# Transformer block: causal linear attention, then top-two mixture-of-experts feed-forward layer

A Trainium2 kernel in raw Bass, and a series of changes to it. Each change is traced through the code, then its result is given.

The kernel handles 16 sequences of 256 tokens, two 128-row tiles each, with one instruction stream per engine and counting semaphores between the streams. In the attention loop PE forms prefix sums of key-value products in PSUM banks 0 to 3 (`prefix`) and of keys in bank 4 (`prefix_denominators`), VectorE multiplies, reduces and divides them (`multiply`, `reduce`, `quotient`), and ScalarE copies results out of banks 6 and 7 and applies the second layer norm. Small VectorE operands such as `rd`, `ps_iota` and `ps_br` are PSUM pieces handed out by `scratch`, and `link` makes VectorE wait on `chain` after each dependent instruction. The router chooses two experts per token in five groups of sequences; indirect DMAs scatter the rows to `x_rows`, blocks of 256 slots pass through the experts, and `mix` adds the weighted results.

## The inputs

The reference program's inputs, by name, type and shape:

~~~text
L0_attn_x: float32 [16, 256, 128]
L0_attn_W_attn: float32 [128, 384]
L0_attn_b_attn: float32 [384]
L0_attn_W_proj: float32 [128, 128]
L0_attn_b_proj: float32 [128]
L0_ffn_W1: float32 [8, 128, 512]
L0_ffn_b1: float32 [8, 512]
L0_ffn_W2: float32 [8, 512, 128]
L0_ffn_b2: float32 [8, 128]
L0_ffn_Wr: float32 [128, 8]
L0_ffn_br: float32 [8]
~~~

## The kernel

This version passes the check below. Parts that the changes do not touch are left out, as marked.

~~~python
import math
from contextlib import ExitStack
import concourse.bass as bass
from concourse import mybir
F32 = mybir.dt.float32
F16 = mybir.dt.float16
BF16 = mybir.dt.bfloat16
I32 = mybir.dt.int32
ALU = mybir.AluOpType
ACT = mybir.ActivationFunctionType
AX = mybir.AxisListType
def block_kernel(nc, x_d, wqkv_d, bqkv_d, wproj_d, bproj_d, w1_d, b1_d, w2_d, b2_d, wr_d, br_d, out_d):
    P = 128
    SEQS, T, D = x_d.shape
    NT = SEQS * T // P
    U = SEQS
    TPU = T // P
    H, DH = 16, D // 16
    E, _, HID = w1_d.shape
    HC = HID // P
    LN_EPS, DEN_EPS = 1e-5, 1e-6
    LN_TILES = [0, 2, 8, 16, 24, 32]
    LOADS = len(LN_TILES) - 1
    assert TPU == 2 and D == P and U == 16
    NPL = DH + 1
    PLB = DH // 2
    KVN = DH * D
    X_SCALE = 2.0 ** 4
    W_TOP = 2.0 ** 9
    H_TOP = 2.0 ** 14
    PIECES = 3
    AHEAD = 4
    TOP = 2
    GPB = 2
    SLOTS = GPB * P
    NBLK = TOP * NT // GPB + E - 1
    REGION = NT * P
    ROW = D + 2
    YROWS = TOP * NT * P
    GROUPS = [3, 4, 3, 3, 3]
    NG = len(GROUPS)
    G_U0 = [sum(GROUPS[:g]) for g in range(NG)]
    G_LAST = [G_U0[g] + GROUPS[g] - 1 for g in range(NG)]
    assert sum(GROUPS) == U
    ended_by = {G_LAST[g]: g for g in range(NG)}
    in_group = [g for g in range(NG) for _ in range(GROUPS[g])]
    FIRST = 3
    T1 = TPU * sum(GROUPS[:FIRST])
    WIDE = max(GROUPS) * TPU * E
    LOGIT, RANK, COUNT, TABLE = 0, WIDE, 2 * WIDE, 2 * WIDE + E
    N1 = (TOP * T1 * P - E * (SLOTS - 1) + SLOTS - 1) // SLOTS
    N2 = NBLK - N1
    assert N1 >= 12 and FIRST == NG - 2
    SPREAD = 6
    EARLY_Y = 2
    part_of = [0 if t < T1 else 1 for t in range(NT)]
    SCATTERS = 2 * NT
    CASTS = {**{s: (3, 3) for s in range(2, 7)}, 7: (2, 0)}
    LOWS = {3: 3, 4: 3, 5: 3, 6: 3, 7: 3, 8: 1}
    KV_AT = {0: 6, 2: 7, **{s: s + 4 for s in range(4, 12)}}
    KV_BEFORE = 6
    X_AT = {8: 3, 9: 4, 10: 4, 11: 5, 12: 7, 13: 5, 14: 6, 15: 6}
    assert sum(a + b for a, b in CASTS.values()) == 2 * sum(LOWS.values()) == 4 * E
    WARM_TURNS = 22
    MAX_AT = [0, 0, 0, 1, 0, 0, 1, 1, 1, 1, 1, 1, 1, 1, 2, 2]
    XG = 6
    HB = 3
    YG = 16
    Y_LOADS = 8
    TPY = NT // Y_LOADS
    xv = x_d.rearrange("s (a p) d -> p (s a) d", p=P)
    ov = out_d.rearrange("s (a p) d -> p (s a) d", p=P)
    x_rows = nc.dram_tensor("x_rows", [E * REGION + SLOTS, ROW], F32).ap()
    y_rows = nc.dram_tensor("y_rows", [YROWS + NBLK * SLOTS + 1, D], F32).ap()
    b2_parts = nc.dram_tensor("b2_parts", [3, E, D], BF16).ap()
    yv = y_rows[0:YROWS, :].rearrange("(p t c) d -> p t c d", p=P, c=TOP)
    with ExitStack() as ctx:
        def sb(name, shape, dt=F32):
            return ctx.enter_context(nc.sbuf_tensor(name, shape, dt))
        def sem(name):
            return ctx.enter_context(nc.semaphore(name))
        ps = ctx.enter_context(nc.psum_tensor("ps", [P, 8, 512], F32))
# ... lines 83 to 163 left out
        yid = sb("yid", [P, NBLK, GPB], I32)
        wf = wraw[:, :].rearrange("p (w n) -> p w n", w=2)
        wf2 = wf[:, 1].rearrange("p (n d) -> p n d", d=D)
        w2p = w2[:, :, :, :, :].rearrange("p e c w d -> p (e c) w d")
        e_s = work[:, 0:2 * TPU * 2 * D].rearrange("p (b t d) -> p b t d", b=2, t=TPU)
        xn1 = work[:, 4 * TPU * D:(4 + AHEAD) * TPU * D].rearrange("p (b t d) -> p b t d", b=AHEAD, t=TPU)
        m_s = work[:, :].rearrange("p (a n) -> p a n", a=TPU)
        rows_h = rows[:, :, 0:D].bitcast(F16)
        in_scratch = [0]
        def scratch(*shape):
            n = math.prod(shape)
            in_scratch[0] += n
            assert in_scratch[0] <= 512
            piece = ps[:, 5, in_scratch[0] - n:in_scratch[0]]
            names = "abcd"[:len(shape)]
            sides = dict(zip(names, shape))
            return piece.rearrange(f"p ({' '.join(names)}) -> p {' '.join(names)}", **sides)
        MOST = max(GROUPS) * TPU
        rd = scratch(TPU, H)
        ps_iota = scratch(E)
        ps_br = scratch(E)
        ps_lg = scratch(MOST, E)
        ps_others = scratch(MOST, E)
        ps_second = scratch(MOST, E)
        def kv_home(u):
            if u in (2, 3):
                half = rows[:, (u - 2) * NT // 2:(u - 1) * NT // 2, :].rearrange("p t w -> p (t w)")
            elif u in (4, 5):
                half = w2[:, (u - 4) * E // 2:(u - 3) * E // 2].rearrange("p e c w d -> p (e c w d)").bitcast(F32)
            elif u >= 8 and u % 4 < 2:
                half = wf[:, 0, u % 2 * E // 2 * HID:(u % 2 + 1) * E // 2 * HID]
            else:
                return kvt[:, u % 2]
            return half[:, 0:TPU * KVN].rearrange("p (a n) -> p a n", a=TPU)
        def kv_before(u):
            return u - 6 if u < 8 else u - 4
        def places(region):
            at = [0]
            def place(n, dt=F32):
                words = n if dt in (F32, I32) else n // 2
                at[0] += words
                assert at[0] <= region.shape[1]
                piece = region[:, at[0] - words:at[0]]
                return piece if dt == F32 else piece.bitcast(dt)
            return place
# ... lines 209 to 261 left out
        den_pfx_done = sem("den_pfx_done")
        y_done = sem("y_done")
        yT_done = sem("yT_done")
        yT_out = sem("yT_out")
        proj_done = sem("proj_done")
        x2_done = sem("x2_done")
        mean_done = sem("mean_done")
        squares_done = sem("squares_done")
        var_done = sem("var_done")
        rstd2_done = sem("rstd2_done")
        shift2_done = sem("shift2_done")
        xs_done = sem("xs_done")
        xh_done = sem("xh_done")
        xl_done = sem("xl_done")
        x2T_done = sem("x2T_done")
        x2T_out = sem("x2T_out")
        lg_done = sem("lg_done")
        lg_out = sem("lg_out")
        picked_done = sem("picked_done")
        rank_done = sem("rank_done")
        rank_out = sem("rank_out")
        pos_done = sem("pos_done")
        x_scattered = [[sem(f"x_scattered{i}_{c}") for c in range(TOP)] for i in range(2)]
        cnt_done = sem("cnt_done")
        cnt_out = sem("cnt_out")
        diag_done = sem("diag_done")
        spread_done = sem("spread_done")
# ... lines 289 to 308 left out
        block = ctx.enter_context(nc.Block())
        def tiles(t, u):
            return t[:, u * TPU:(u + 1) * TPU]
        loaded_with = [g for g in range(LOADS) for _ in range(LN_TILES[g], LN_TILES[g + 1], TPU)]
        def tiles_of(g):
            return slice(G_U0[g] * TPU, (G_LAST[g] + 1) * TPU)
        def group_tiles(g):
            return GROUPS[g] * TPU
        def slots_of(g):
            first = G_U0[g] * TPU + g
            return slice(first, first + group_tiles(g) + 1)
        def routed(g, at, n):
            if g > FIRST or g == FIRST and at >= RANK:
                return ps[:, 6, at:at + n]
            return ps[:, 7, T + at:T + at + n]
        @block.sync
        def _(sp):
# ... lines 326 to 345 left out
            for n in range(NBLK):
                b = n % XG
                if n in (0, N1):
                    i = 0 if n == 0 else 1
                    sp.wait_ge(table_done, 2 * (i + 1))
                    for c in range(TOP):
                        sp.wait_ge(x_scattered[i][c], 16 * (NT - T1 if i else T1))
                sp.load(regs[b:b + 1], table_i[0:1, 0, n:n + 1])
                row = sp.snap(regs[b], min_val=0, max_val=E * REGION)
# ... lines 355 to 357 left out
                rows_of_block = x_rows[bass.ds(row, SLOTS), :]
                sp.dma_start_transpose(xgT[:, b], rows_of_block[:, 0:D].bitcast(F16)).then_inc(x_turned[b], 16)
                sp.dma_start(ids[:, b], rows_of_block[:, D:ROW].rearrange("(g p) w -> p g w", p=P)).then_inc(ids_in[b], 16)
            for b in range(YG):
# ... lines 362 to 371 left out
        def _(pool):
# ... lines 373 to 375 left out
            nc.gpsimd.memset(neg1[:], -1.0).then_inc(const_done, 1)
            nc.gpsimd.memset(den_eps[:], DEN_EPS).then_inc(const_done, 1)
            nc.gpsimd.memset(ln_eps[:], LN_EPS / X_SCALE ** 2).then_inc(const_done, 1)
            nc.gpsimd.memset(ones_b[:], 1.0).then_inc(const_done, 1)
# ... lines 380 to 412 left out
            pool.wait_ge(late_done, 9)
            nc.gpsimd.tensor_scalar(iota8[:], iota[:], float(-E), None, ALU.add).then_inc(late_done, 1)
            nc.gpsimd.tensor_scalar(base_h[:, :, :], iota[0:1, :].unsqueeze(1).broadcast_to([1, max(GROUPS) * TPU, E]),
                                    float(REGION), None, ALU.mult).then_inc(late_done, 1)
            nc.gpsimd.iota(ints[:, :], [[TOP, NT]], base=0, channel_multiplier=TOP * NT).then_inc(late_done, 1)
            nc.gpsimd.iota(slot_i[:, :, :], [[SLOTS, N2], [P, GPB]], base=0, channel_multiplier=1).then_inc(late_done, 1)
            pool.wait_ge(late_done, 13)
            nc.gpsimd.tensor_copy(slot_f[:, :], slot_i[:, 0, :]).then_inc(late_done, 1)
            nc.gpsimd.tensor_scalar(spare[:, :, :], slot_i[:, :, :], float(YROWS + N1 * SLOTS), None, ALU.add).then_inc(late_done, 1)
            def token_ids():
                pool.wait_ge(late_done, 15)
                pool.wait_ge(pfx_done, 4 * TPU)
                nc.gpsimd.tensor_copy(rows[:, :, D], ints[:, :]).then_inc(ids_done, 1)
            def kv_products(u):
# ... lines 427 to 432 left out
                for a in range(TPU):
# ... lines 434 to 436 left out
                    nc.gpsimd.tensor_tensor(kv_home(u)[:, a].rearrange("p (j h i) -> p j h i", j=DH, i=DH),
                                            k.unsqueeze(1).broadcast_to([P, DH, H, DH]),
                                            vt.unsqueeze(3).broadcast_to([P, DH, H, DH]), ALU.mult).then_inc(kv_done, 1)
            def weights_low(n):
                e = n % E
# ... lines 442 to 447 left out
            def power_2(u):
                pool.wait_ge(var_done, u + 1)
                nc.gpsimd.tensor_tensor(tiles(rstd[:, 1], u), tiles(var, u), tiles(neghalf, u), ALU.pow).then_inc(rstd2_done, 1)
            def scatter_x(n):
                t, c = n // TOP, n % TOP
                g = in_group[t // TPU]
                pool.wait_ge(ids_done, 1)
                pool.wait_ge(pos_done, g + 1)
                pool.wait_ge(xl_done, t // TPU + 1)
                nc.gpsimd.indirect_dma_start(out=x_rows, out_offset=bass.IndirectOffsetOnAxis(ap=pos_i[:, c, t:t + 1], axis=0),
                                             in_=rows[:, t, :], in_offset=None).then_inc(x_scattered[part_of[t]][c], 16)
            layer_norm_1(3)
            layer_norm_1(4)
# ... lines 461 to 506 left out
        def _(act):
# ... lines 508 to 533 left out
            for u in range(U):
# ... lines 535 to 537 left out
                if u == U - 4:
                    act.wait_ge(b1T_done, 1)
                    nc.scalar.activation(b1T[:, :], ps[:, 6, 0:E * HC], ACT.Copy).then_inc(b1T_out, 1)
            def cast_weights(k):
                n, scaled = k // 2, k % 2
# ... lines 543 to 547 left out
                else:
                    act.wait_ge(pfx_done, (5 + e // (E // 2)) * TPU)
                    raw, high = wf2[:, e * HC:(e + 1) * HC], w2p[:, e * HC:(e + 1) * HC, 0]
                    scale = sc[:, 13:14]
                nc.scalar.activation(raw if scaled else high, raw, ACT.Copy, scale=scale).then_inc(wcast_done, 1)
            def copy_yT(u):
                act.wait_ge(yT_done, u + 1)
                if u >= 2:
                    act.wait_ge(proj_done, u - 1)
                nc.scalar.activation(xT_s[:, u % 2, :], ps[:, 6, 0:T], ACT.Copy).then_inc(yT_out, 1)
            def copy_x2(u):
                act.wait_ge(proj_done, u + 1)
                for a in range(TPU):
                    t = u * TPU + a
                    ins = nc.scalar.activation(x[:, t], ps[:, 7, a * P:(a + 1) * P], ACT.Copy, accum_out=sums[:, t:t + 1])
                ins.then_inc(x2_done, 1)
            def statistics(u):
                act.wait_ge(x2_done, u + 1)
                nc.scalar.activation(tiles(mean, u), tiles(sums, u), ACT.Copy, scale=-1.0 / D).then_inc(mean_done, 1)
                act.wait_ge(mean_done, u + 1)
                for a in range(TPU):
# ... lines 569 to 575 left out
            def norm_2(u):
                act.wait_ge(rstd2_done, u + 1)
                for a in range(TPU):
                    t = u * TPU + a
                    ins = nc.scalar.activation(shift[:, 1, t:t + 1], rstd[:, 1, t:t + 1], ACT.Copy, scale=mean[:, t:t + 1])
                ins.then_inc(shift2_done, 1)
                act.wait_ge(shift2_done, u + 1)
                if u >= 4:
                    act.wait_ge(xl_done, u - 3)
                    act.wait_ge(x2T_done, u - 3)
                for a in range(TPU):
                    t = u * TPU + a
                    ins = nc.scalar.activation(xs[:, u % 4, a], x[:, t], ACT.Identity, bias=shift[:, 1, t:t + 1],
                                               scale=rstd[:, 1, t:t + 1])
                ins.then_inc(xs_done, 1)
                act.wait_ge(xs_done, u + 1)
                nc.scalar.activation(tiles(rows_h, u)[:, :, 0:D], xs[:, u % 4], ACT.Copy).then_inc(xh_done, 1)
            def copy_x2T(u):
                act.wait_ge(x2T_done, u + 1)
                if u >= 3:
                    act.wait_ge(lg_done, u - 2)
                nc.scalar.activation(xsT[:, u % 3, :], ps[:, 6, T:2 * T], ACT.Copy).then_inc(x2T_out, 1)
            def copy_logits(g):
                act.wait_ge(lg_done, G_LAST[g] + 1)
                nc.scalar.activation(lg[:, tiles_of(g), :],
                                     routed(g, LOGIT, group_tiles(g) * E).rearrange("p (t e) -> p t e", e=E),
                                     ACT.Copy).then_inc(lg_out, 1)
            cast = 0
            for s in range(U):
                if s >= 3:
# ... lines 606 to 615 left out
                if s == 1:
                    act.wait_ge(scale_done, 1)
                    nc.scalar.activation(b1s[:], b1T[:], ACT.Copy, scale=sc[:, 17:18]).then_inc(b1s_done, 1)
                if s >= 2:
                    norm_2(s - 2)
# ... lines 621 to 624 left out
            def hidden(n):
                if n in (0, N1):
                    act.wait_ge(b1s_done, 1)
                    act.wait_ge(table_done, 4 if n else 2)
                act.load(regs[n % 2:n % 2 + 1], table_i[0:1, 1, n:n + 1])
                e = act.snap(regs[n % 2], min_val=0, max_val=E - 1)
# ... lines 631 to 640 left out
                nc.scalar.activation(hh[:, n % HB, 2:HC].rearrange("p c n -> p (c n)"), ps[:, 2 * (n % HB) + 1, :],
                                     ACT.Copy).then_inc(hi2_done, 1)
            def copy_y(n):
                act.wait_ge(down_done, n + 1)
                if n >= YG:
                    act.wait_ge(y_scattered[n % YG], 16 * GPB * ((n - YG) // YG + 1))
                nc.scalar.activation(ysb[:, n % YG], ps[:, 7, 0:GPB * D].rearrange("p (g d) -> p g d", g=GPB),
                                     ACT.Copy).then_inc(y_out, 1)
            statistics(U - 1)
            copy_x2T(U - 3)
# ... lines 651 to 664 left out
            for t in range(NT):
                act.wait_ge(y_in[t // TPY], 16)
                nc.scalar.activation(yg[:, t, 0], yg[:, t, 0], ACT.Copy, scale=r1[:, 2, t:t + 1]).then_inc(first_done, 1)
        @block.vector
        def _(dve):
            count = {"chain": 0}
            def link(ins):
                count["chain"] += 1
                ins.then_inc(chain, 1)
                dve.wait_ge(chain, count["chain"])
# ... lines 675 to 683 left out
            def variance(t0, t1, scale):
                return nc.vector.tensor_scalar(lnt[:, 4, t0:t1], lnt[:, 6, t0:t1], LN_EPS, scale, ALU.add, ALU.mult)
            def stats(t0, t1):
                for t in range(t0, t1):
                    nc.vector.bn_stats(st[:, t, :], x[:, t, :]).then_inc(bn_done, 1)
            def group_moments(g):
                dve.wait_ge(bn_done, LN_TILES[g + 1])
                moments(LN_TILES[g], LN_TILES[g + 1], -1.0)
                variance(LN_TILES[g], LN_TILES[g + 1], 1.0).then_inc(stats_done, 1)
            def copy_xT(u):
                dve.wait_ge(xT_done, u + 1)
                if u >= 2:
                    dve.wait_ge(qkv_done, u - 1)
                nc.vector.tensor_copy(xT_s[:, u % 2, :], ps[:, u % 2, 0:T]).then_inc(xT_out, 1)
            def phi(u):
                par = u % 2
                dve.wait_ge(exp_done, u + 1)
                nc.vector.scalar_tensor_tensor(out=tiles(qk, u).rearrange("p a d -> p (a d)"),
                                               in0=e_s[:, par].rearrange("p t d -> p (t d)"), scalar=1.0,
                                               in1=ps[:, 2 + par, :], op0=ALU.min, op1=ALU.max).then_inc(phi_done, 1)
            def weights_max(e, w):
                nc.vector.tensor_reduce(wm[:, w, e:e + 1], wf[:, w, e * HID:(e + 1) * HID], AX.X, ALU.max,
                                        apply_absolute_value=True).then_inc(chain, 1)
                count["chain"] += 1
# ... lines 708 to 715 left out
            def bias_pieces(out, cols):
                twice = lambda a: a[:, cols].unsqueeze(1).broadcast_to([PIECES, TPU, cols.stop - cols.start])
                nc.vector.scalar_tensor_tensor(out=out[0:PIECES], in0=twice(bias_next), scalar=less[:, 1:2], in1=twice(bias_rest),
                                               op0=ALU.mult, op1=ALU.add).then_inc(bias_done, 1)
            def maxima(n0, n1):
                for n in range(n0, n1):
                    dve.wait_ge((w1_in, w2_in)[n // E], 16)
                    weights_max(n % E, n // E)
# ... lines 724 to 748 left out
            def maxima_over_columns():
                dve.wait_ge(b1T_out, 1)
                nc.vector.tensor_reduce(sc[:, 2:3], b1T[:, :], AX.X, ALU.max, apply_absolute_value=True).then_inc(wmax_done, 1)
                dve.wait_ge(chain, count["chain"])
                nc.vector.tensor_reduce(sc[:, 0:2], wm[:, :, :], AX.X, ALU.max).then_inc(wmax_done, 1)
            def maxima_over_partitions():
                dve.wait_ge(maxT_done, 1)
                nc.vector.tensor_reduce(max3[:, :], ps[0:3, 6, T:T + P], AX.X, ALU.max).then_inc(max3_done, 1)
            def scales():
                i32 = lambda a, b: sc[:, a:b].bitcast(I32)
                EXPONENT = 0x7F800000
                link(nc.vector.tensor_scalar(sc[:, 8:10], sc[:, 4:6], 1e-18, None, ALU.max))
                link(nc.vector.tensor_scalar(i32(10, 12), i32(8, 10), EXPONENT, None, ALU.bitwise_and))
                link(nc.vector.scalar_tensor_tensor(out=sc[:, 14:15], in0=sc[:, 10:11], scalar=2.0 * D, in1=sc[:, 6:7],
                                                    op0=ALU.mult, op1=ALU.add))
                link(nc.vector.tensor_scalar(i32(15, 16), i32(14, 15), EXPONENT, None, ALU.bitwise_and))
                link(nc.vector.reciprocal(sc[:, 16:17], sc[:, 15:16]))
                link(nc.vector.reciprocal(sc[:, 9:10], sc[:, 11:12]))
                link(nc.vector.tensor_scalar(sc[:, 13:14], sc[:, 9:10], W_TOP, None, ALU.mult))
                link(nc.vector.tensor_scalar(sc[:, 17:18], sc[:, 16:17], H_TOP, None, ALU.mult))
                link(nc.vector.tensor_scalar(sc[:, 12:13], sc[:, 17:18], 1.0 / X_SCALE, None, ALU.mult))
                nc.vector.tensor_copy(sc[:, 18:19], sc[:, 12:13]).then_inc(scale_done, 1)
            def bias_scales():
                link(nc.vector.tensor_tensor(sc[:, 19:20], sc[:, 17:18], sc[:, 13:14], ALU.mult))
                link(nc.vector.reciprocal(sc[:, 20:21], sc[:, 19:20]))
                dve.wait_ge(small_in[6], 16)
                link(nc.vector.tensor_scalar(b2s[:, :], b2r[:, :], sc[0:E, 19:20], None, ALU.mult))
                link(nc.vector.tensor_copy(b2hml[:, 0], b2s[:, :]))
                link(nc.vector.tensor_tensor(b2f[:, :], b2s[:, :], b2hml[:, 0], ALU.subtract))
                link(nc.vector.tensor_copy(b2hml[:, 1], b2f[:, :]))
                nc.vector.tensor_tensor(b2hml[:, 2], b2f[:, :], b2hml[:, 1], ALU.subtract).then_inc(b2_done, 1)
                dve.wait_ge(small_in[4], 16)
                link(nc.vector.tensor_scalar(br_s[:, :], br[:, :], X_SCALE, None, ALU.mult))
                link(nc.vector.tensor_copy(ps_br, br_s[:, :]))
                link(nc.vector.tensor_copy(ps_iota, iota8[:, :]))
            def multiply(s, a):
                t = s * TPU + a
                dve.wait_ge(pfx_done, t + 1)
                if s >= 1:
                    dve.wait_ge(red_done, t - TPU + 1)
                q = qk[:, t, 0:D].unsqueeze(1).unsqueeze(1).broadcast_to([P, 2, PLB, D])
                nc.vector.tensor_tensor(m_s[:, a, 0:DH * D].rearrange("p (b j n) -> p b j n", b=2, j=PLB),
                                        ps[:, 2 * a:2 * a + 2, :].rearrange("p b (j n) -> p b j n", j=PLB),
                                        q, ALU.mult).then_inc(m_done, 1)
            def multiply_denominators(s):
                dve.wait_ge(den_pfx_done, s + 1)
                nc.vector.tensor_tensor(m_s[:, :, DH * D:NPL * D], ps[:, 4, 0:TPU * D].rearrange("p (a n) -> p a n", a=TPU),
                                        tiles(qk, s)[:, :, 0:D], ALU.mult).then_inc(m_done, 1)
            def reduce(s, a):
                dve.wait_ge(m_done, 3 * s + 3)
                nc.vector.tensor_reduce(nd[:, s % 2, a, :], m_s[:, a].rearrange("p (n i) -> p n i", i=DH), AX.X,
                                        ALU.add).then_inc(red_done, 1)
            def quotient(s):
                par = s % 2
                dve.wait_ge(red_done, (s + 1) * TPU)
                ndp = nd[:, par].rearrange("p a (j h) -> p a j h", j=NPL)
                link(nc.vector.tensor_scalar(rd, ndp[:, :, DH, :], DEN_EPS, None, ALU.add))
                link(nc.vector.reciprocal(rd, rd))
                if s >= 2:
                    dve.wait_ge(yT_done, s - 1)
                nc.vector.tensor_tensor(y_s[:, par].rearrange("p a (h j) -> p a j h", j=DH), ndp[:, :, 0:DH, :],
                                        rd.unsqueeze(2).broadcast_to([P, TPU, DH, H]), ALU.mult).then_inc(y_done, 1)
            def split_low(u):
                dve.wait_ge(xh_done, u + 1)
                nc.vector.tensor_tensor(tiles(rows_h, u)[:, :, D:2 * D], xs[:, u % 4], tiles(rows_h, u)[:, :, 0:D],
                                        ALU.subtract).then_inc(xl_done, 1)
            def places_of(g):
                n, gt = group_tiles(g), tiles_of(g)
                if g < NG - 1:
                    return ps_lg[:, 0:n], ps_others[:, 0:n], ps_second[:, 0:n], ps_br, ps_iota
                return lg[:, gt], r8[:, 1, 0:n], hot[:, 1, gt], br_s[:, :], iota8[:, :]
            def top(g, values, best, where):
                n = group_tiles(g)
                iota_t = places_of(g)[4].unsqueeze(1).broadcast_to([P, n, E])
                link(nc.vector.tensor_reduce(best, values, AX.X, ALU.max))
                link(nc.vector.tensor_tensor(r8[:, 0, 0:n], values, best.unsqueeze(2).broadcast_to([P, n, E]), ALU.is_equal))
                link(nc.vector.tensor_tensor(r8[:, 2, 0:n], iota_t, r8[:, 0, 0:n], ALU.mult))
                link(nc.vector.tensor_reduce(where, r8[:, 2, 0:n], AX.X, ALU.min))
            def one_hot(g, where, out):
                n = group_tiles(g)
                iota_t = places_of(g)[4].unsqueeze(1).broadcast_to([P, n, E])
                link(nc.vector.tensor_tensor(out, iota_t, where.unsqueeze(2).broadcast_to([P, n, E]), ALU.is_equal))
            def choose_first(g):
                gt = tiles_of(g)
                logit, _, _, bias, _ = places_of(g)
                dve.wait_ge(lg_out, g + 1)
                link(nc.vector.tensor_tensor(logit, lg[:, gt, :], bias.unsqueeze(1).broadcast_to([P, group_tiles(g), E]), ALU.add))
                top(g, logit, r1[:, 0, gt], rows[:, gt, D + 1])
                one_hot(g, rows[:, gt, D + 1], hot[:, 0, gt, :])
            def choose_second(g):
# ... lines 839 to 848 left out
                with nc.allow_low_precision(reason="counts of at most 32 tiles, exact in fp16"):
                    nc.vector.tensor_reduce(picked[:, mine.stop, :], picked[:, mine, :].rearrange("p t e -> p e t"), AX.X,
                                            ALU.add).then_inc(picked_done, 1)
            def positions(g):
                gt = tiles_of(g)
# ... lines 854 to 860 left out
                with nc.allow_low_precision(reason="whole numbers below 2 ** 24"):
                    nc.vector.tensor_reduce(pos_i[:, :, gt], prod[:, :, 0:n, :], AX.X, ALU.add).then_inc(pos_done, 1)
            def counts(i):
                dve.wait_ge(cnt_done, i + 1)
                nc.vector.tensor_copy(cnt8[:, 1], routed((0, FIRST)[i], COUNT, E)).then_inc(cnt_out, 1)
                dve.wait_ge(cnt_out, i + 1)
            full, ends, sums, mine = t8[:, 0, 0], t8[:, 1, 0], cnt8, t8[:, 2]
            def table_full(i):
                link(nc.vector.tensor_scalar(cnt_i[:, :], cnt8[:, 1], float(SLOTS - 1) if i else 0.0, None, ALU.add))
                link(nc.vector.tensor_scalar(cnt_i[:, :], cnt_i[:, :], SLOTS.bit_length() - 1, None, ALU.logical_shift_right))
                link(nc.vector.tensor_copy(full, cnt_i[:, :]))
            def table_ends(i):
                if i == 1:
                    link(nc.vector.tensor_tensor(full, full, used[:, 2], ALU.subtract))
                link(nc.vector.tensor_tensor_scan(ends, ones[:, 0:E], full, 0.0, ALU.mult, ALU.add))
                link(nc.vector.tensor_tensor(cnt8[:, 0], ends, full, ALU.subtract))
# ... lines 877 to 885 left out
            def table_pick(i):
                link(nc.vector.tensor_scalar(t8[:, 3, 1], iota[:, :], t1[:, 1:2], None, ALU.is_equal))
                link(nc.vector.tensor_tensor(mine, sums[:, :, :], t8[:, 3, 1].unsqueeze(1).broadcast_to([P, 2, E]), ALU.mult))
                link(nc.vector.tensor_reduce(t1[:, 2:4], mine, AX.X, ALU.add))
            def table_start(i):
                link(nc.vector.tensor_tensor(t1[:, 4:5], col[:, :], t1[:, 2:3], ALU.subtract))
                link(nc.vector.tensor_scalar(t1[:, 5:6], t1[:, 3:4], float(-SLOTS), 0.0, ALU.add, ALU.max))
                link(nc.vector.scalar_tensor_tensor(out=t1[:, 6:7], in0=t1[:, 4:5], scalar=float(SLOTS), in1=t1[:, 5:6],
                                                    op0=ALU.mult, op1=ALU.min))
            def table_row(i):
                link(nc.vector.scalar_tensor_tensor(out=t1[:, 7:8], in0=t1[:, 1:2], scalar=float(REGION), in1=t1[:, 6:7],
                                                    op0=ALU.mult, op1=ALU.add))
                link(nc.vector.tensor_scalar(t1[:, 8:9], t1[:, 1:2], float(E - 1), None, ALU.min))
                link(nc.vector.tensor_scalar(t1[:, 9:10], t1[:, 1:2], float(-E), None, ALU.add))
            def table_bounds(i):
                link(nc.vector.scalar_tensor_tensor(out=t1[:, 10:11], in0=t1[:, 4:5], scalar=float(SLOTS), in1=t1[:, 6:7],
                                                    op0=ALU.mult, op1=ALU.subtract))
                link(nc.vector.tensor_tensor(t1[:, 11:12], t1[:, 3:4], t1[:, 6:7], ALU.subtract))
            def table_diag(i):
                n = (N1, N2)[i]
                for k in range(5):
                    nc.vector.tensor_scalar(diag[:, k, 0:n], ident[:, 0:n], t1[:, 7 + k:8 + k], None, ALU.mult).then_inc(diag_done, 1)
            def table_copies(i):
                n, n0 = (N1, N2)[i], (0, N1)[i]
# ... lines 910 to 914 left out
            def foreign_slots():
                over_n = slot_f[:, :].unsqueeze(1).broadcast_to([P, N2, GPB])
                over_g = lambda k: table_f[:, k, N1:NBLK].unsqueeze(2).broadcast_to([P, N2, GPB])
                nc.vector.tensor_tensor(outside[:, 0], over_n, over_g(1), ALU.is_lt).then_inc(chain, 1)
                nc.vector.tensor_tensor(outside[:, 1], over_n, over_g(2), ALU.is_ge).then_inc(chain, 1)
                count["chain"] += 2
                dve.wait_ge(chain, count["chain"])
                link(nc.vector.tensor_tensor(outside[:, 0], outside[:, 0], outside[:, 1], ALU.max))
                link(nc.vector.tensor_tensor(aside[:, :, :], outside[:, 0], spare[:, :, :], ALU.mult))
            dve.wait_ge(late_done, 15)
            dve.wait_ge(phi_done, U)
            dve.wait_ge(v_done, U)
            for s in range(U):
                multiply(s, 0)
                if s == 0:
                    maxima(sum(MAX_AT), 2 * E)
                    maxima_over_columns()
                multiply(s, 1)
                multiply_denominators(s)
                if s == 1:
                    maxima_over_partitions()
                if s - 4 in ended_by:
                    choose_first(ended_by[s - 4])
                    choose_second(ended_by[s - 4])
                reduce(s, 0)
                if s == 1:
                    dve.wait_ge(wall_done, 1)
                    link(nc.vector.tensor_copy(sc[:, 4:7], ps[:, 6, T + P:T + P + 3]))
                reduce(s, 1)
                if s == U - 1:
                    table_copies(0)
                quotient(s)
# ... lines 947 to 971 left out
            def gates():
# ... lines 973 to 975 left out
                link(nc.vector.reciprocal(r1[:, 7, :], r1[:, 2, :]))
                nc.vector.tensor_scalar(r1[:, 2, :], r1[:, 7, :], sc[:, 20:21], None, ALU.mult).then_inc(gates_done, 1)
                dve.wait_ge(gates_done, 1)
                nc.vector.tensor_tensor(r1[:, 7, :], r1[:, 2, :], r1[:, 4, :], ALU.mult).then_inc(gates_done, 1)
                dve.wait_ge(gates_done, 2)
            def inner(n):
                return ps[:, 2 * (n % HB):2 * (n % HB) + 2, :].rearrange("p b (h n) -> p (b h) n", n=SLOTS)
            def hidden_high(n):
                dve.wait_ge(hid_done, 2 * n + 1)
                if n >= HB:
                    dve.wait_ge(down_done, n - HB + 1)
                nc.vector.tensor_copy(hh[:, n % HB, 0:2], inner(n)[:, 0:2]).then_inc(hi_done, 1)
            def hidden_low(n):
                dve.wait_ge(hi_done, n + 1)
                dve.wait_ge(hi2_done, n + 1)
                nc.vector.tensor_tensor(hl[:, n % HB], inner(n), hh[:, n % HB], ALU.subtract).then_inc(lo_done, 1)
            def y_rows_of(n):
                dve.wait_ge(ids_in[n % XG], 16 * (n // XG + 1))
                first = table_f[:, 0, n:n + 1]
                if n < N1:
                    nc.vector.scalar_tensor_tensor(out=yid[:, n, :], in0=ids[:, n % XG, :, 1], scalar=first,
                                                   in1=ids[:, n % XG, :, 0], op0=ALU.not_equal, op1=ALU.add).then_inc(yid_done, 1)
                else:
                    link(nc.vector.scalar_tensor_tensor(out=ytok[:, n % 2, :], in0=ids[:, n % XG, :, 1], scalar=first,
# ... lines 1000 to 1032 left out
            def mix(g):
                gt = slice(g * TPY, (g + 1) * TPY)
                dve.wait_ge(y_in[g], 16)
                for t in range(gt.start, gt.stop):
                    nc.vector.scalar_tensor_tensor(out=x[:, t], in0=yg[:, t, 1], scalar=r1[:, 7, t:t + 1], in1=x[:, t],
                                                   op0=ALU.mult, op1=ALU.add).then_inc(mix_half, 1)
                dve.wait_ge(mix_half, gt.stop)
                dve.wait_ge(first_done, gt.stop)
                nc.vector.tensor_tensor(x[:, gt], x[:, gt], yg[:, gt, 0], ALU.add).then_inc(mix_done, 1)
            for g in range(Y_LOADS):
                mix(g)
        @block.tensor
        def _(pe):
# ... lines 1046 to 1084 left out
            def prefix(u, a):
                pe.wait_ge(kv_done, u * TPU + a + 1)
                if u >= 1:
                    pe.wait_ge(m_done, 3 * (u - 1) + a + 1)
                kv = [kv_home(u)[:, b, :] for b in range(TPU)]
                for g in range(2):
                    o = ps[:, 2 * a + g, :]
                    cols = slice(g * PLB * D, (g + 1) * PLB * D)
                    if a == 1:
                        nc.tensor.matmul(o, ones[:, :], kv[0][:, cols], start=True, stop=False)
                    ins = nc.tensor.matmul(o, tri[:, :], kv[a][:, cols], start=(a == 0), stop=True)
                ins.then_inc(pfx_done, 1)
            def prefix_denominators(u):
                if u >= 1:
                    pe.wait_ge(m_done, 3 * u)
                k = [qk[:, u * TPU + b, D:2 * D] for b in range(TPU)]
                nc.tensor.matmul(ps[:, 4, 0:D], tri[:, :], k[0], start=True, stop=False)
                nc.tensor.matmul(ps[:, 4, D:2 * D], tri[:, :], k[1], start=False, stop=False)
                nc.tensor.matmul(ps[:, 4, D:2 * D], ones[:, :], k[0], start=False, stop=True).then_inc(den_pfx_done, 1)
            def turn_y(u):
                pe.wait_ge(y_done, u + 1)
                if u >= 1:
                    pe.wait_ge(yT_out, u)
                if u >= 3:
                    pe.wait_ge(x2T_out, u - 2)
                for a in range(TPU):
                    ins = nc.tensor.transpose(ps[:, 6, a * P:(a + 1) * P], y_s[:, u % 2, a], ident[:, :])
                ins.then_inc(yT_done, 1)
            def proj(u):
# ... lines 1114 to 1124 left out
            def turn_x2(u):
                pe.wait_ge(xs_done, u + 1)
                pe.wait_ge(yT_out, min(u + 3, U))
                if u >= 1:
                    pe.wait_ge(x2T_out, u)
                for a in range(TPU):
                    ins = nc.tensor.transpose(ps[:, 6, T + a * P:T + (a + 1) * P], xs[:, u % 4, a], ident[:, :])
                ins.then_inc(x2T_done, 1)
            def logits(u):
                g = in_group[u]
                pe.wait_ge(x2T_out, u + 1)
                pe.wait_ge(x2_done, min(u + 3, U))
                pe.wait_ge(small_in[3], 16)
                for a in range(TPU):
                    o = routed(g, LOGIT + ((u - G_U0[g]) * TPU + a) * E, E)
                    ins = nc.tensor.matmul(o, xsT[:, u % 3, a * P:(a + 1) * P], wr[:, :], start=True, stop=True)
                ins.then_inc(lg_done, 1)
            def ranks(g):
                n = group_tiles(g)
                mine = slots_of(g)
                pe.wait_ge(picked_done, g + 1)
                pe.wait_ge(lg_out, g + 1)
                pe.wait_ge(x2_done, min(G_LAST[g] + 4, U))
                if g in (FIRST - 1, NG - 1):
                    nc.tensor.matmul(routed(g, COUNT, E), ones_h[:, :], picked[:, mine.stop, :],
                                     start=True, stop=True).then_inc(cnt_done, 1)
                flat = lambda t: t.rearrange("p t e -> p (t e)")
                nc.tensor.matmul(routed(g, RANK, n * E), ones_h[0:1, :], flat(base_h[:, 0:n, :]), start=True, stop=False)
                nc.tensor.matmul(routed(g, RANK, n * E), before_h[:, :], flat(picked[:, mine.start + 1:mine.stop, :]),
                                 start=False, stop=False)
                for i in range(n):
                    tail = picked[:, mine.start + i, :].unsqueeze(1).broadcast_to([P, n - i, E])
                    ins = nc.tensor.matmul(routed(g, RANK + i * E, (n - i) * E).rearrange("p (t e) -> p t e", e=E), ones_h[:, :],
                                           tail, start=False, stop=(i == n - 1))
                ins.then_inc(rank_done, 1)
            def spread(i):
                n = (N1, N2)[i]
                pe.wait_ge(diag_done, 5 * (i + 1))
                nc.tensor.matmul(routed((0, FIRST)[i], TABLE, 5 * n).rearrange("p (k n) -> p k n", k=5),
                                 ones[:, :], diag[:, :, 0:n], start=True, stop=True).then_inc(spread_done, 1)
# ... lines 1165 to 1168 left out
            pe.wait_ge(v_done, U)
            prefix_denominators(0)
            pe.wait_ge(b1T_out, 1)
            pe.wait_ge(small_in[2], 16)
            for s in range(U):
                if s + 1 < U:
                    prefix(s + 1, 0)
                if s == 1:
                    pe.wait_ge(max3_done, 1)
                    nc.tensor.matmul(ps[:, 6, T + P:T + P + 3], max3[:, :].broadcast_to([3, P]), ident[0:3, 0:3], start=True,
                                     stop=True).then_inc(wall_done, 1)
                if s == U - 1:
                    pe.wait_ge(x2_done, s)
                    spread(0)
                if s >= 3:
                    turn_x2(s - 3)
                if s + 1 < U:
                    prefix(s + 1, 1)
                    prefix_denominators(s + 1)
                if s - 4 in ended_by:
                    ranks(ended_by[s - 4])
                elif s == U - 1:
                    pe.wait_ge(table_done, 2)
                    logits(s - 3)
                elif s >= 3:
                    logits(s - 3)
                turn_y(s)
                if s - 4 in ended_by:
                    pe.wait_ge(rank_out, ended_by[s - 4] + 1)
                    if s == U - 3:
                        pe.wait_ge(cnt_out, 1)
                    logits(s - 3)
                if s - 3 in ended_by:
                    pe.wait_ge(lg_out, ended_by[s - 3] + 1)
                proj(s)
                if s == 0:
                    pe.wait_ge(wmax_done, 2)
                    nc.tensor.transpose(ps[0:3, 6, T:T + P], sc[:, 0:3], ident[:, :]).then_inc(maxT_done, 1)
            pe.wait_ge(m_done, 3 * U)
            pe.wait_ge(wlo_done, 2 * E)
# ... lines 1209 to 1211 left out
            def expert(n):
                pe.load(regs[n % 4:n % 4 + 1], table_i[0:1, 1, n:n + 1])
                experts[n] = pe.snap(regs[n % 4], min_val=0, max_val=E - 1)
            def second_layer(n, c, w):
                return w2[:, bass.ds(experts[n], 1), c, w].rearrange("p a d -> p (a d)")
            def second_bias(n):
                return b2p[:, bass.ds(experts[n], 1), :].broadcast_to([P, GPB, D])
            def addresses(n, c):
                for w in range(2):
                    pe.lower_ap(second_layer(n, c, w))
                if c == HC - 1:
                    pe.lower_ap(second_bias(n))
# ... lines 1224 to 1281 left out
_INS = ['L0_attn_x', 'L0_attn_W_attn', 'L0_attn_b_attn', 'L0_attn_W_proj', 'L0_attn_b_proj', 'L0_ffn_W1', 'L0_ffn_b1',
        'L0_ffn_W2', 'L0_ffn_b2', 'L0_ffn_Wr', 'L0_ffn_br']
def kernel(**inputs):
# ... lines 1285 to 1290 left out
    for name in _INS:
        a = _np.ascontiguousarray(inputs[name])
        arrays[f"in_{name}_dram"] = a
        args.append(nc.dram_tensor(f"in_{name}_dram", a.shape, _mybir.dt.from_np(a.dtype), kind="ExternalInput").ap())
    out = nc.dram_tensor("out_dram", inputs['L0_attn_x'].shape, F32, kind="ExternalOutput").ap()
# ... lines 1296 to 1299 left out
~~~

## The check

Each version is built for the chip and then run in the instruction-level simulator with its race detector on. The run must end, and the outputs must be finite and agree with the reference within bounds. A version can fail by a data race (a PSUM bank conflict among them), a semaphore race, a deadlock, NaN or inf, wrong values, a read of memory that it has not written, or a refusal by the build. The simulator fills memory that was never written with NaN and refuses most reads of bytes that still belong to an earlier tile.

## Change 1, to the kernel above

This one passes the check and is taken as given; later changes start from it.

~~~diff
--- before.py
+++ after.py
@@ -53,6 +53,7 @@
     assert N1 >= 12 and FIRST == NG - 2
     SPREAD = 6
     EARLY_Y = 2
+    SIDED = 10
     part_of = [0 if t < T1 else 1 for t in range(NT)]
     SCATTERS = 2 * NT
     CASTS = {**{s: (3, 3) for s in range(2, 7)}, 7: (2, 0)}
@@ -173,8 +174,8 @@
         def scratch(*shape):
             n = math.prod(shape)
             in_scratch[0] += n
-            assert in_scratch[0] <= 512
-            piece = ps[:, 5, in_scratch[0] - n:in_scratch[0]]
+            assert TPU * D + in_scratch[0] <= 512
+            piece = ps[:, 4, TPU * D + in_scratch[0] - n:TPU * D + in_scratch[0]]
             names = "abcd"[:len(shape)]
             sides = dict(zip(names, shape))
             return piece.rearrange(f"p ({' '.join(names)}) -> p {' '.join(names)}", **sides)
@@ -185,6 +186,7 @@
         ps_lg = scratch(MOST, E)
         ps_others = scratch(MOST, E)
         ps_second = scratch(MOST, E)
+        ps_xs = ps[:, 5, 0:TPU * D].rearrange("p (a d) -> p a d", a=TPU)
         def kv_home(u):
             if u in (2, 3):
                 half = rows[:, (u - 2) * NT // 2:(u - 1) * NT // 2, :].rearrange("p t w -> p (t w)")
@@ -273,6 +275,7 @@
         xs_done = sem("xs_done")
         xh_done = sem("xh_done")
         xl_done = sem("xl_done")
+        xs_beside = sem("xs_beside")
         x2T_done = sem("x2T_done")
         x2T_out = sem("x2T_out")
         lg_done = sem("lg_done")
@@ -590,6 +593,10 @@
                 ins.then_inc(xs_done, 1)
                 act.wait_ge(xs_done, u + 1)
                 nc.scalar.activation(tiles(rows_h, u)[:, :, 0:D], xs[:, u % 4], ACT.Copy).then_inc(xh_done, 1)
+                if u < SIDED:
+                    if u >= 1:
+                        act.wait_ge(xl_done, u)
+                    nc.scalar.activation(ps_xs, xs[:, u % 4], ACT.Copy).then_inc(xs_beside, 1)
             def copy_x2T(u):
                 act.wait_ge(x2T_done, u + 1)
                 if u >= 3:
@@ -779,6 +786,7 @@
                 nc.vector.tensor_tensor(b2hml[:, 2], b2f[:, :], b2hml[:, 1], ALU.subtract).then_inc(b2_done, 1)
                 dve.wait_ge(small_in[4], 16)
                 link(nc.vector.tensor_scalar(br_s[:, :], br[:, :], X_SCALE, None, ALU.mult))
+            def second_sides():
                 link(nc.vector.tensor_copy(ps_br, br_s[:, :]))
                 link(nc.vector.tensor_copy(ps_iota, iota8[:, :]))
             def multiply(s, a):
@@ -796,21 +804,25 @@
                                         tiles(qk, s)[:, :, 0:D], ALU.mult).then_inc(m_done, 1)
             def reduce(s, a):
                 dve.wait_ge(m_done, 3 * s + 3)
-                nc.vector.tensor_reduce(nd[:, s % 2, a, :], m_s[:, a].rearrange("p (n i) -> p n i", i=DH), AX.X,
+                nc.vector.tensor_reduce(nd[:, s % 2, a].rearrange("p (h j) -> p j h", j=NPL),
+                                        m_s[:, a].rearrange("p (j h i) -> p j h i", j=NPL, i=DH), AX.X,
                                         ALU.add).then_inc(red_done, 1)
             def quotient(s):
                 par = s % 2
                 dve.wait_ge(red_done, (s + 1) * TPU)
-                ndp = nd[:, par].rearrange("p a (j h) -> p a j h", j=NPL)
-                link(nc.vector.tensor_scalar(rd, ndp[:, :, DH, :], DEN_EPS, None, ALU.add))
+                ndp = nd[:, par].rearrange("p a (h j) -> p a h j", j=NPL)
+                link(nc.vector.tensor_scalar(rd, ndp[:, :, :, DH], DEN_EPS, None, ALU.add))
                 link(nc.vector.reciprocal(rd, rd))
                 if s >= 2:
                     dve.wait_ge(yT_done, s - 1)
-                nc.vector.tensor_tensor(y_s[:, par].rearrange("p a (h j) -> p a j h", j=DH), ndp[:, :, 0:DH, :],
-                                        rd.unsqueeze(2).broadcast_to([P, TPU, DH, H]), ALU.mult).then_inc(y_done, 1)
+                nc.vector.tensor_tensor(y_s[:, par].rearrange("p a (h j) -> p a h j", j=DH), ndp[:, :, :, 0:DH],
+                                        rd.unsqueeze(3).broadcast_to([P, TPU, H, DH]), ALU.mult).then_inc(y_done, 1)
             def split_low(u):
                 dve.wait_ge(xh_done, u + 1)
-                nc.vector.tensor_tensor(tiles(rows_h, u)[:, :, D:2 * D], xs[:, u % 4], tiles(rows_h, u)[:, :, 0:D],
+                if u < SIDED:
+                    dve.wait_ge(xs_beside, u + 1)
+                whole = ps_xs if u < SIDED else xs[:, u % 4]
+                nc.vector.tensor_tensor(tiles(rows_h, u)[:, :, D:2 * D], whole, tiles(rows_h, u)[:, :, 0:D],
                                         ALU.subtract).then_inc(xl_done, 1)
             def places_of(g):
                 n, gt = group_tiles(g), tiles_of(g)
@@ -931,6 +943,8 @@
                     maxima_over_columns()
                 multiply(s, 1)
                 multiply_denominators(s)
+                if s == 3:
+                    second_sides()
                 if s == 1:
                     maxima_over_partitions()
                 if s - 4 in ended_by:
@@ -1097,6 +1111,7 @@
             def prefix_denominators(u):
                 if u >= 1:
                     pe.wait_ge(m_done, 3 * u)
+                    pe.wait_ge(y_done, u)
                 k = [qk[:, u * TPU + b, D:2 * D] for b in range(TPU)]
                 nc.tensor.matmul(ps[:, 4, 0:D], tri[:, :], k[0], start=True, stop=False)
                 nc.tensor.matmul(ps[:, 4, D:2 * D], tri[:, :], k[1], start=False, stop=False)
@@ -1184,7 +1199,6 @@
                     turn_x2(s - 3)
                 if s + 1 < U:
                     prefix(s + 1, 1)
-                    prefix_denominators(s + 1)
                 if s - 4 in ended_by:
                     ranks(ended_by[s - 4])
                 elif s == U - 1:
@@ -1193,6 +1207,8 @@
                 elif s >= 3:
                     logits(s - 3)
                 turn_y(s)
+                if s + 1 < U:
+                    prefix_denominators(s + 1)
                 if s - 4 in ended_by:
                     pe.wait_ge(rank_out, ended_by[s - 4] + 1)
                     if s == U - 3:
~~~

## Change 2, on top of change 1

~~~diff
--- before.py
+++ after.py
@@ -1111,7 +1111,6 @@
             def prefix_denominators(u):
                 if u >= 1:
                     pe.wait_ge(m_done, 3 * u)
-                    pe.wait_ge(y_done, u)
                 k = [qk[:, u * TPU + b, D:2 * D] for b in range(TPU)]
                 nc.tensor.matmul(ps[:, 4, 0:D], tri[:, :], k[0], start=True, stop=False)
                 nc.tensor.matmul(ps[:, 4, D:2 * D], tri[:, :], k[1], start=False, stop=False)
~~~

The change removes the wait on `y_done` from `prefix_denominators`. Two things are to be checked: whether the `y_done` wait in `turn_y` precedes each later `prefix_denominators` in PE order and reaches the same count, and whether every DVE access to the `scratch` pieces in bank 4 stays ordered against the matmuls into that bank.

In PE pass s, `turn_y(s)` begins with `pe.wait_ge(y_done, u + 1)`, which is `y_done` at s + 1. The next call is `prefix_denominators(s + 1)`, whose removed wait asked for `y_done` at u = s + 1, the same count. Calls u = 1 to 15 each have `turn_y(u - 1)` ahead of them in the same stream; `prefix_denominators(0)`, before the loop, skipped the wait through `if u >= 1`. The removed wait was therefore already met each time.

On DVE, `second_sides` at s = 3, the loop's choices at s = 6, 10 and 13, and the `rd` instructions of `quotient(s)` all come no later than the instruction that raises `y_done` to s + 1. The wait in `turn_y(s)` so puts them ahead of the three matmuls into bank 4, and `m_done` at 3u does so for the reads of columns 0 to 255.

In the other direction, `multiply_denominators(s + 1)` waits for `den_pfx_done` at s + 2, carried by the third matmul. The Trainium skill's TensorE page has matmuls complete in program order, so all three have landed. Both directions stay ordered.

Verdict: it passes the check.

Result: the version passed the check.

## Change 3, on top of change 1

~~~diff
--- before.py
+++ after.py
@@ -1199,6 +1199,7 @@
                     turn_x2(s - 3)
                 if s + 1 < U:
                     prefix(s + 1, 1)
+                    prefix_denominators(s + 1)
                 if s - 4 in ended_by:
                     ranks(ended_by[s - 4])
                 elif s == U - 1:
@@ -1207,8 +1208,6 @@
                 elif s >= 3:
                     logits(s - 3)
                 turn_y(s)
-                if s + 1 < U:
-                    prefix_denominators(s + 1)
                 if s - 4 in ended_by:
                     pe.wait_ge(rank_out, ended_by[s - 4] + 1)
                     if s == U - 3:
~~~

The change issues `prefix_denominators(s + 1)` right after `prefix(s + 1, 1)`, ahead of `ranks`, `logits` and `turn_y(s)`. Two things are to be checked: whether `quotient(s)` can raise `y_done` to `s + 1` without any PE instruction now queued behind that wait, and whether the matmuls into bank 4 stay ordered against the DVE accesses to the `scratch` pieces.

PE now stops in `prefix_denominators(s + 1)` until `y_done` is s + 1. By then `prefix(s + 1, 1)` has seen `m_done` at 3s + 2, so DVE is past `multiply(s, 1)`. What `quotient(s)` still needs lies ahead of the stop: `den_pfx_done` s + 1 comes from pass s - 1 or from before the loop, and `yT_done` s - 1 from `turn_y(s - 2)`. At s = 1, `maxT_done` comes from pass 0, and the `wall_done` matmul stands before `prefix(2, 1)`. At s = 6, 10 and 13, `lg_out` g + 1 was already awaited by PE before `proj(s - 1)`, and `ranks` consumes `picked_done` rather than feeding it. At s = 15 the call is skipped. No circle forms.

`turn_y(s)` now stands behind these matmuls, so the order rests on `pe.wait_ge(y_done, u)` with u = s + 1. That count is raised by the last instruction of `quotient(s)`, after pass s's `second_sides`, choices and `rd` accesses in DVE's queue. Pass s + 1 enters bank 4 through `multiply_denominators(s + 1)`, behind `den_pfx_done` s + 2. Both directions are ordered.

Verdict: it passes the check.

Result: the version passed the check.

## Change 4, on top of change 1

~~~diff
--- before.py
+++ after.py
@@ -174,8 +174,8 @@
         def scratch(*shape):
             n = math.prod(shape)
             in_scratch[0] += n
-            assert TPU * D + in_scratch[0] <= 512
-            piece = ps[:, 4, TPU * D + in_scratch[0] - n:TPU * D + in_scratch[0]]
+            assert in_scratch[0] <= 512
+            piece = ps[:, 5, in_scratch[0] - n:in_scratch[0]]
             names = "abcd"[:len(shape)]
             sides = dict(zip(names, shape))
             return piece.rearrange(f"p ({' '.join(names)}) -> p {' '.join(names)}", **sides)
~~~

The change places the `scratch` pieces at the start of bank 5 instead of the upper half of bank 4, with `ps_xs` left as declared. Two things are to be checked: whether `rd`, `ps_iota`, `ps_br` and the other pieces occupy columns disjoint from `ps_xs`, and whether ScalarE's writes of `ps_xs` are ordered against every DVE access to bank 5.

`scratch` now gives bank 5 columns 0 to 31 to `rd`, 32 to 39 to `ps_iota`, 40 to 47 to `ps_br`, and 48 to 239 to the three 64-word pieces. `ps_xs` is `ps[:, 5, 0:TPU * D]`, columns 0 to 255, so it covers all of them. A later `ps_xs` write would destroy `ps_br` before `choose_first(0)` reads it at s = 6. That second fault, of values, needs a read; the conflict below is met earlier, at the access itself.

`xs_beside` is awaited in `split_low(u)`, and `xl_done` u in `norm_2(u)` only for u of 1 or more. That pair orders the write of `norm_2(u)` only after DVE work up to `split_low(u - 1)` and before DVE work from `split_low(u)` on. `second_sides` writes `ps_br` at s = 3 between two `split_low` calls, or before the first; one ScalarE write of `ps_xs` belongs in that same gap, and neither count separates them. The `den_pfx_done` 4 awaited by `multiply_denominators(3)` comes from PE pass 2, while `turn_x2`, which waits for `xs_done`, starts in pass 3.

DVE and ScalarE thus write bank 5 unordered on all 128 partitions. The Trainium skill's PSUM page makes that a collision on the chip when the two meet in time, even for disjoint columns.

Verdict: it fails with a data race.

Result: the version failed with a data race.

~~~text
PsumBankConflict: PSUM bank conflict (core 0): Activation WRITE(ps) and the earlier DVE WRITE(ps) both use PSUM bank 5, partitions 0-31, and nothing orders them: the earlier instruction is DVE instruction #172 and engine Activation is only synchronized with DVE instructions through #160. Two engines may not access one 2048-byte PSUM bank within the same 32-partition quadrant at the same time, reads included and whether or not their bytes overlap (here partitions 0-127 on DVE and 0-127 on Activation): the bank is one single-ported RAM per partition and the hardware does not arbitrate. On trn2 the NEFF runs to completion and NRT reports TRAINIUM_NC_ERROR_TYPE_PSUM_COLLISION (NRT_EXEC_COMPLETED_WITH_ERR, code 1004), a colliding read can return corrupted data and a colliding Activation or DVE write is mostly dropped; measured for every pairing of a PE write, an Activation read or write and a DVE read or write in one block, clean across quadrants and across banks. Order the two with a semaphore wait, or put them on different banks. (neuron-cc's scheduler fences such pairs, in a pass concourse does not run; Tile serializes the accesses to each PSUM bank.)
[cut]
~~~
